# A change to a kernel

A Trainium2 kernel in raw Bass. Each change is traced through the code before it is run; then its result is given, and at the end why.

## The inputs

From the reference program:

~~~python
kernel_name = 'mk_xattn_ffn_d1_seqx_r4_6b61cf'
~~~

The reference program's inputs, by name, type and shape:

~~~text
x: float32 [16, 512, 256]
ctx_1024: float32 [16, 1601, 256]
mask_BxSxS2_ik1: int32 [16, 512, 1601]
L0_xattn_Wq: float32 [256, 256]
L0_xattn_bq: float32 [256]
L0_xattn_Wk: float32 [256, 256]
L0_xattn_bk: float32 [256]
L0_xattn_Wv: float32 [256, 256]
L0_xattn_bv: float32 [256]
L0_xattn_ln_gamma: float32 [256]
L0_xattn_ln_beta: float32 [256]
L0_ffn_wg: float32 [256, 8]
L0_ffn_w1: float32 [8, 256, 1024]
L0_ffn_b1: float32 [8, 1024]
L0_ffn_w2: float32 [8, 1024, 256]
L0_ffn_b2: float32 [8, 256]
~~~

## The kernel

This version passes the check below. Parts that the changes do not touch are left out, as marked.

~~~python
from contextlib import ExitStack
import concourse.bass as bass
from concourse import mybir
ALU = mybir.AluOpType
ACT = mybir.ActivationFunctionType
AX = mybir.AxisListType
F32 = mybir.dt.float32
F32R = mybir.dt.float32r
BF16 = mybir.dt.bfloat16
I32 = mybir.dt.int32
U32 = mybir.dt.uint32
P = 128
NB, SQ, D = 16, 512, 256
SK = 1601
KT = D // P
QT = SQ // P
NT = NB * QT
JF = SK // P
JR = SK - JF * P
JT = JF + 1
PIECES = [(0, 4), (4, 7), (7, 10), (10, JT)]
CH = 512
NC = (SK + CH - 1) // CH
CW = 2 * ((SK + 2 * NC - 1) // (2 * NC))
SKP = NC * CW
EXPERTS, HID = 8, 1024
TOKENS = NB * SQ
CAP = TOKENS // EXPERTS
ROW = D + 4
SCALE = 1.0 / float(D) ** 0.5
EPS = 1e-5
# ... lines 32 to 37 stand in the diff
        self.name = name
        self.first, self.loop_from, self.period, self.loops, self.last = first, loop_from, period, loops, last
    def run(self, eng, step):
        counts = [eng.alloc_register(f"{self.name}{n}") for n in range(3)]
# ... lines 42 to 48 left out
class At:
# ... lines 50 to 52 left out
    def value(self, f):
        v = f(self.t)
        if self.it is None:
            return v
        by = f(self.t + self.pipe.period) - v
        assert all(f(self.t + n * self.pipe.period) == v + n * by for n in range(self.pipe.loops))
        return v + self.it * by
    def count(self, f):
        v = self.value(f)
        assert not isinstance(v, int) or v > 0, "a wait for nothing"
        return v
# ... lines 64 to 71 left out
def tile_ok(t):
    return 0 <= t < NT
# ... lines 74 to 93 left out
def small_groups(t):
# ... lines 95 to 97 left out
        out.append(("places", b - 2))
    if tile_ok(t - 2):
        out.append(("value", t - 2))
    if tile_ok(t - 3):
# ... lines 102 to 108 stand in the diff
SETUP_SMALL = [("setup", 0)]
READ_BY_ACT = ("logits",)
SMALLS = SETUP_SMALL + [g for t in range(FIRST_STEP, LAST_STEP + 1) for g in small_groups(t)]
SMALL_NO = {g: n for n, g in enumerate(SMALLS)}
SMALL_READ = {g: n for n, g in enumerate(g for g in SMALLS if g[0] not in READ_BY_ACT)}
def nth(table, group, t0, per=1):
    kind, of, *rest = group
    def f(t):
        shift = (t - t0) // per
        return table[(kind, of + shift, *rest)] + 1
    return f
def attention(nc, dram, keep):
    with ExitStack() as ctx:
        def sb(name, shape, dt=F32):
            return ctx.enter_context(nc.sbuf_tensor(name, shape, dt))
        def sem(name):
            return ctx.enter_context(nc.semaphore(name))
        ident = keep["ident"]
        tri = sb("tri", [P, P], BF16)
        ones = sb("ones", [P, P], BF16)
# ... lines 129 to 135 stand in the diff
        mqk = sb("mqk", [P, KT, D])
        qbias = sb("qbias", [P, KT])
        kbias = sb("kbias", [P, D])
        bqk = sb("bqk", [P, 1])
        bkw = sb("bkw", [P, KT, P])
        kb_sum = sb("kb_sum", [P, QT])
# ... lines 142 to 163 stand in the diff
        negmax = sb("negmax", [P, 2])
# ... lines 165 to 171 stand in the diff
        bn1 = sb("bn1", [P, 6])
        mv1 = sb("mv1", [P, 2])
        ve1 = sb("ve1", [P, 1])
        rstd1 = sb("rstd1", [P, 1])
# ... lines 176 to 194 left out
        count = sb("count", [P, EXPERTS])
        countb = sb("countb", [P, EXPERTS], BF16)
        placed = sb("placed", [P, QT, EXPERTS])
# ... lines 198 to 201 left out
        slot = [sb(f"slot{n}", [P, QT], U32) for n in range(2)]
        blank = sb("blank", [P, ROW])
        scores = ctx.enter_context(nc.psum_tensor("scores", [P, NC, CH], F32))
        turn = [ctx.enter_context(nc.psum_tensor(f"turn{n}", [P, CH], F32)) for n in range(2)]
# ... lines 206 to 212 stand in the diff
                     "out_full attn_ready ctx_hi_done ctx_lo_done xres_beta "
                     "value_set bn1_set mv1_set var1 rstd1 scaled_set x1_done bn2_set mv2_set var2 rstd2 xn2_done "
                     "bnx_set mvx_set varx rstdx xnorm_done kb_sum_set "
                     "best_set below_set gates_done tied_set pick_set onehot_done added_set count_set countb_set "
                     "placed_set place_set base_set over_set part_set slot_ready gsum_set gate_done token_set token_next "
                     "store0 store1 scatter0 scatter1").split():
            S[name] = sem(name)
        MET = (S["consts"], 14)
        store_done = [S["store0"], S["store1"]]
        scatter_done = [S["scatter0"], S["scatter1"]]
        ctx_in_done = [S[f"ctx_in{n}"] for n in range(QT)]
        xres_in = [S[f"xres_in{n}"] for n in range(4)]
        x_v = dram["x"].rearrange("b (i p) d -> b p i d", p=P)
        ctx_v = dram["ctx"]
        mask_v = dram["mask"].rearrange("b (i p) k -> (b i) p k", p=P)
# ... lines 228 to 233 stand in the diff
        def piece_in(at, eng):
            loads = 2 if at.quarter == QT - 1 else 1
            eng.wait_ge(ctx_in_done[at.quarter], at.count(lambda t: 16 * loads * (t // QT + 2)))
        block = ctx.enter_context(nc.Block())
        @block.sync
        def _(sp):
            def load_piece(nb, q):
# ... lines 241 to 244 left out
                if j1 == JT:
                    sp.dma_start(ctx_in[0:JR, JF, :], ctx_v[nb, JF * P:SK, :]).then_inc(ctx_in_done[q], 16)
            for dst, src in ((wq, "wq"), (wk, "wk")):
                sp.dma_start(dst[:], dram[src].rearrange("(k p) n -> p k n", p=P)).then_inc(S["wqk_in"], 16)
            for dst, src in ((bq, "bq"), (bk, "bk")):
                sp.dma_start(dst[:], dram[src].rearrange("(k p) -> p k", p=P), allow_slow_non_contiguous=True) \
                    .then_inc(S["wqk_in"], 16)
            load_piece(0, 0)
            sp.dma_start(xb[:], x_v[0]).then_inc(S["x_in"], 16)
            for dst, src in ((wv, "wv"), (wg, "wg")):
                sp.dma_start(dst[:], dram[src].rearrange("(k p) n -> p k n", p=P)).then_inc(S["weights_in"], 16)
            for dst, src in ((bv_all, "bv"), (gamma_all, "gamma"), (beta_all, "beta")):
                sp.dma_start(dst[:], dram[src].partition_broadcast(P)).then_inc(S["bcast_in"], 16)
            for q in range(1, QT):
                load_piece(0, q)
            def step(at):
# ... lines 261 to 267 left out
                if tile_ok(t + 1):
# ... lines 269 to 272 left out
                    sp.dma_start(mask_in[:], mask_v[at.value(lambda t: t + 1)]).then_inc(S["mask_in"], 16)
                if tile_ok(t):
# ... lines 275 to 278 left out
                    sp.dma_start(xres[t % 4][:], x_t[at.value(lambda t: t)]).then_inc(xres_in[t % 4], 16)
                nb, q = (t - 2) // QT + 2, (t - 2) % QT
                if 0 < nb < NB:
                    turn_full, ctx_hi_done, ctx_lo_done = at.ahead(sp, nth(TURN_NO, ("ctx", nb - 1, 2 * q + 1), t, QT),
# ... lines 283 to 285 left out
                    sp.wait_ge(S["turn_full"], turn_full)
                    sp.wait_ge(S["ctx_hi_done"], ctx_hi_done)
                    sp.wait_ge(S["ctx_lo_done"], ctx_lo_done)
                    load_piece(at.value(lambda t: (t - 2) // QT + 2), q)
                if 0 < b + 2 < NB and r == 3:
                    kb_sum_set, = at.ahead(sp, lambda t: t // QT + 2)
# ... lines 292 to 297 stand in the diff
                    sp.dma_start(slots.rearrange("(c p n) w -> c p n w", c=2 * QT, p=P)[t],
                                 blank[:].unsqueeze(1).broadcast_to([P, TOKENS // P // (2 * QT), ROW])) \
                        .then_inc(S["blanks_out"], 16)
            ATTENTION.run(sp, step)
            for n in range(2):
                sp.wait_ge(store_done[n], 16 * NT // 2)
                sp.wait_ge(scatter_done[n], 16 * NT // 2)
        @block.gpsimd
        def _(pool):
            g = nc.gpsimd
            g.memset(ident[:], 0.0).then_inc(S["consts"], 1)
            g.memset(tri[:], 0.0).then_inc(S["consts"], 1)
            g.memset(ones[:], 1.0).then_inc(S["consts"], 1)
            g.memset(halves[:], -0.5).then_inc(S["consts"], 1)
            for n in range(2):
                g.memset(mask_add[n][:, SK:SKP], MASKED).then_inc(S["consts"], 1)
                for part in (ctxT_hi[n], ctxT_lo[n]):
                    g.memset(part[:, :, SK:SKP].bitcast(F32), 0.0).then_inc(S["consts"], 1)
            g.iota(rank[:], pattern=[[0, QT], [-1, EXPERTS]], base=EXPERTS, channel_multiplier=0,
                   allow_small_or_imprecise_dtypes=True).then_inc(S["consts"], 1)
            g.iota(token[:], pattern=[[P, QT]], base=0, channel_multiplier=1,
                   allow_small_or_imprecise_dtypes=True).then_inc(S["consts"], 1)
            pool.wait_ge(S["consts"], 12)
            g.affine_select(out=ident[:], in_=ident[:], compare_op=ALU.not_equal, fill=1.0, base=0,
                            pattern=[[-1, P]], channel_multiplier=1).then_inc(S["consts"], 1)
            g.affine_select(out=tri[:], in_=tri[:], compare_op=ALU.is_ge, fill=1.0, base=0,
                            pattern=[[-1, P]], channel_multiplier=1).then_inc(S["consts"], 1)
# ... lines 325 to 330 stand in the diff
                full = min(j1, JF)
                par = b % 2
                pool.wait_ge(S["ctx_hi_done"], at.count(lambda t: t + QT + 1))
                last = g.tensor_tensor(out=ctx_lo[par][:, j0:full, :], in0=ctx_in[:, j0:full, :],
                                       in1=ctx_hi[par][:, j0:full, :].bitcast(F32), op=ALU.subtract)
                if j1 == JT:
                    last = g.tensor_tensor(out=ctx_lo[par][0:JR, JF, :], in0=ctx_in[0:JR, JF, :],
                                           in1=ctx_hi[par][0:JR, JF, :].bitcast(F32), op=ALU.subtract)
                last.then_inc(S["ctx_lo_done"], 1)
            def step(at):
# ... lines 341 to 352 left out
                if batch_ok(b - 2):
# ... lines 354 to 361 left out
                    if t == 2 * QT:
                        pool.wait_ge(S["blanks_out"], 2 * QT * 16)
                    for i in range(QT) if b - 2 == NB - 1 else SCATTERED[r]:
# ... lines 365 to 368 left out
                if batch_ok(b + 1):
                    low_part(at, b + 1, r)
                if tile_ok(t - 1):
# ... lines 372 to 377 stand in the diff
            a = nc.scalar
            def evac(at, group, t0, per, out, in_, **kw):
                act.wait_ge(S["turn_full"], at.count(nth(TURN_NO, group, t0, per)))
                a.activation(out, in_, kw.pop("func", ACT.Copy), **kw).then_inc(S["turn_evac"], 1)
            def ctx_high(at, i):
                par = (at.batch + 1) % 2
                g = ("ctx", at.batch + 1, i)
                keys = piece_keys(i // 2)
                evac(at, g, at.t, QT, ctxT_hi[par][:, i % 2, keys], turn[TURN_NO[g] % 2][:, 0:keys.stop - keys.start])
# ... lines 387 to 392 stand in the diff
                    for c in range(NC):
                        g = ("probs", t - 1, c)
                        bank = turn[TURN_NO[g] % 2]
                        if c < NC - 1:
                            dst, src = probsT_hi[:, 4 * c:4 * c + 4, :].rearrange("p j q -> p (j q)"), bank[:]
                        else:
                            dst, src = probsT_hi[0:JR, JF, :], bank[0:JR, 0:P]
                        evac(at, g, t, 1, dst, src)
                if batch_ok(b + 1):
# ... lines 402 to 408 stand in the diff
                                 accum_out=rowsum[:, t % 2:t % 2 + 1]).then_inc(S["exp_done"], 1)
                if batch_ok(b + 1):
                    par = (b + 1) % 2
# ... lines 412 to 414 left out
                    last = a.activation(ctx_hi[par][:, j0:full, :], ctx_in[:, j0:full, :], ACT.Copy)
                    if j1 == JT:
                        last = a.activation(ctx_hi[par][0:JR, JF, :], ctx_in[0:JR, JF, :], ACT.Copy)
                    last.then_inc(S["ctx_hi_done"], 1)
# ... lines 419 to 423 left out
                if tile_ok(t - 1):
                    act.wait_ge(S["sum_inv"], at.count(lambda t: t))
                    act.wait_ge(S["out_full"], at.count(lambda t: t))
                    a.activation(attn[:], outp[:, 0:D], ACT.Copy, scale=rsum[:, (t - 1) % 2:(t - 1) % 2 + 1]) \
                        .then_inc(S["attn_ready"], 1)
                if tile_ok(t - 3):
                    act.wait_ge(S["small_full"], at.count(nth(SMALL_NO, ("logits", t - 3), t)))
# ... lines 431 to 434 left out
                if batch_ok(b + 1):
                    if r == 1:
                        for k in range(KT):
                            g = ("xn", b + 1, k)
                            evac(at, g, t, QT, xnT[:, k, :], turn[TURN_NO[g] % 2][:])
                    if r == 2:
                        for m in range(KT):
                            g = ("qk", b + 1, m)
                            evac(at, g, t, QT, qkT_hi[par][:, m, :], turn[TURN_NO[g] % 2][:],
                                 func=ACT.Identity, bias=qbias[:, m:m + 1])
                if batch_ok(b - 1) and r == 2:
# ... lines 446 to 451 stand in the diff
            v = nc.vector
            TT, TS, STT = v.tensor_tensor, v.tensor_scalar, v.scalar_tensor_tensor
            dve.wait_ge(S["consts"], 14)
            dve.wait_ge(S["blank_set"], 3)
            v.memset(count[:], 0.0).then_inc(S["count_set"], 1)
            dve.wait_ge(S["wqk_in"], 64)
# ... lines 458 to 460 left out
            dve.wait_ge(S["small_full"], 1)
            v.tensor_copy(qbias[:], small[:, 0:KT])
            v.tensor_copy(kbias[:], small[:, D:2 * D])
            v.tensor_copy(bqk[:], small[:, KT:KT + 1]).then_inc(S["small_read"], 1)
            dve.wait_ge(S["small_read"], 1)
            dve.wait_ge(S["bcast_in"], 48)
            def low(at, group, t0, per, out, psum, hi, bias=None):
                dve.wait_ge(S["turn_evac"], at.count(nth(TURN_NO, group, t0, per)))
                if bias is None:
                    ins = TT(out=out, in0=psum, in1=hi.bitcast(F32), op=ALU.subtract)
                else:
                    ins = STT(out=out, in0=psum, scalar=bias, in1=hi.bitcast(F32), op0=ALU.add, op1=ALU.subtract)
                ins.then_inc(S["turn_low"], 1)
# ... lines 474 to 492 left out
            def step(at):
# ... lines 494 to 528 left out
                if tile_ok(t):
                    o = t % 2
                    scores_full, mask_ready = at.ahead(dve, lambda t: t + 1,
                        lambda t: t + 1)
                    dve.wait_ge(*MET)
                    dve.wait_ge(S["scores_full"], scores_full)
# ... lines 535 to 541 left out
                    STT(out=fullmax[:, o:o + 1], in0=rowmax[:, o:o + 1], scalar=SCALE, in1=kb,
                        op0=ALU.mult, op1=ALU.add).then_inc(S["max_full"], 1)
                    dve.wait_ge(S["max_full"], at.count(lambda t: t + 1))
                    TT(out=negmax[:, o:o + 1], in0=kb, in1=fullmax[:, o:o + 1], op=ALU.subtract) \
# ... lines 546 to 551 stand in the diff
                        dve.wait_ge(S["turn_full"], at.count(nth(TURN_NO, ("xn2", t - 4, 0), t)))
                    dve.wait_ge(S["rstd2"], at.count(lambda t: t - 2))
                    TS(xn2[:], row[k][:, i, 0:D], mv2[:, 0:1], row[k][:, i, D + 1:D + 2], ALU.subtract, ALU.mult) \
                        .then_inc(S["xn2_done"], 1)
# ... lines 556 to 559 left out
                if tile_ok(t - 2):
                    dve.wait_ge(S["small_full"], at.count(nth(SMALL_NO, ("value", t - 2), t)))
                    TT(out=value[:], in0=small[:, D:2 * D], in1=bv_all[:], op=ALU.add).then_inc(S["small_read"], 1)
                    dve.wait_ge(S["small_read"], at.count(nth(SMALL_READ, ("value", t - 2), t)))
                    v.bn_stats(bn1[:], value[:]).then_inc(S["bn1_set"], 1)
                if batch_ok(b + 1):
# ... lines 566 to 584 left out
                    if r == 2:
                        turned, = at.ahead(dve, nth(TURN_NO, ("xn", b + 1, 1), t, QT))
                        dve.wait_ge(*MET)
                        dve.wait_ge(S["turn_full"], turned)
# ... lines 589 to 592 left out
                        last.then_inc(S["kb_sum_set"], 1)
                        dve.wait_ge(S["kb_sum_set"], at.count(lambda t: t // QT + 2))
# ... lines 595 to 597 left out
                if tile_ok(t - 2):
# ... lines 599 to 604 left out
                    STT(out=scaled[:], in0=value[:], scalar=mv1[:, 0:1], in1=gamma_all[:],
                        op0=ALU.subtract, op1=ALU.mult).then_inc(S["scaled_set"], 1)
# ... lines 607 to 616 left out
            def router(at):
# ... lines 618 to 622 left out
                TT(out=below[:], in0=logits[:], in1=wide(best[:]), op=ALU.subtract).then_inc(S["below_set"], 1)
# ... lines 624 to 662 left out
        def _(pe):
            mm = nc.tensor.matmul
# ... lines 665 to 677 left out
            def small_free(at, group, t0, per=1):
                before = SMALLS[SMALL_NO[group] - 1]
                def prior(t):
                    g = SMALLS[nth(SMALL_NO, group, t0, per)(t) - 2]
                    assert g[0] == before[0]
                    return g[1] + 1 if g[0] in READ_BY_ACT else SMALL_READ[g] + 1
                pe.wait_ge(S["logits_read" if before[0] in READ_BY_ACT else "small_read"], at.count(prior))
            def three(out, w_hi, w_lo, m_hi, m_lo, first, last):
                mm(out, w_hi, m_hi, start=first, stop=False)
                mm(out, w_hi, m_lo, start=False, stop=False)
                return mm(out, w_lo, m_hi, start=False, stop=last)
# ... lines 689 to 711 left out
            def score_chunk(at, c):
# ... lines 713 to 726 left out
                if c == NC - 1:
                    last.then_inc(S["scores_full"], 1)
            def probs_turn(at, c):
# ... lines 730 to 737 left out
                last.then_inc(S["turn_full"], 1)
            def attend(at, j0, j1):
                t = at.t
                par = (t - 1) // QT % 2
                if j0 == 0:
                    if tile_ok(t - 2):
                        pe.wait_ge(S["attn_ready"], at.count(lambda t: t - 1))
                    if (t - 1) % QT == 0:
                        pe.wait_ge(S["ctx_lo_done"], at.count(lambda t: (t - 1) + QT))
                for j in range(j0, j1):
                    n = P if j < JF else JR
                    if j % 4 == 0:
                        pe.wait_ge(S["turn_low"], at.count(nth(SPLITS, ("probs", t - 1, j // 4), t)))
                    last = three(outp[:, 0:D], probsT_hi[0:n, j, :], probsT_lo[0:n, j, :],
                                 ctx_hi[par][0:n, j, :], ctx_lo[par][0:n, j, :], j == 0, j == JT - 1)
                if j1 == JT:
                    last.then_inc(S["out_full"], 1)
            def ctx_turn(at, i):
# ... lines 756 to 761 left out
                last.then_inc(S["turn_full"], 1)
            def step(at):
# ... lines 764 to 776 left out
                if batch_ok(b - 1) and r == 3:
# ... lines 778 to 781 left out
                    flat = lambda a: a.rearrange("p i e -> p (i e)")
# ... lines 783 to 787 left out
                    mm(region, ones[:], countb[:].unsqueeze(1).broadcast_to([P, QT, EXPERTS]), start=False, stop=True) \
                        .then_inc(S["small_full"], 1)
                if tile_ok(t - 2):
                    pe.wait_ge(S["attn_ready"], at.count(lambda t: t - 1))
                    bank = turn_bank(at, ("attn", t - 2, 0), t, 1)
                    for k in range(KT):
                        last = nc.tensor.transpose(bank[:, k * P:k * P + P], attn[:, k * P:k * P + P], ident[:])
                    last.then_inc(S["turn_full"], 1)
                if tile_ok(t - 1):
# ... lines 797 to 808 stand in the diff
                    for k in range(KT):
                        last = nc.tensor.transpose(bank[:, k * P:k * P + P], xn2[:, k * P:k * P + P], ident[:])
# ... lines 811 to 816 stand in the diff
                    attend(at, 10, JT)
                if tile_ok(t - 3):
                    pe.wait_ge(S["turn_evac"], at.count(nth(TURN_NO, ("xn2", t - 3, 0), t)))
                    small_free(at, ("logits", t - 3), t)
                    for k in range(KT):
                        last = mm(small[:, 0:EXPERTS], xn2T[:, k, :], wg[:, k, :], start=(k == 0), stop=(k == KT - 1))
                    last.then_inc(S["small_full"], 1)
                if batch_ok(b + 1):
                    if r == 1:
                        pe.wait_ge(S["xnorm_done"], at.count(lambda t: t // QT + 2))
                        for k in range(KT):
                            bank = turn_bank(at, ("xn", b + 1, k), t, QT)
                            for i in range(QT):
                                last = nc.tensor.transpose(bank[:, i * P:i * P + P], xb[:, i, k * P:k * P + P],
                                                           ident[:])
                            last.then_inc(S["turn_full"], 1)
                    if r == 2:
                        pe.wait_ge(S["turn_evac"], at.count(nth(TURN_NO, ("xn", b + 1, 1), t, QT)))
                        for m in range(KT):
                            bank = turn_bank(at, ("qk", b + 1, m), t, QT)
                            for k in range(KT):
                                last = mm(bank[:], mqk[:, k, m * P:m * P + P], xnT[:, k, :],
# ... lines 839 to 844 stand in the diff
SG = 512
GROUPS = CAP // SG
ST = SG // P
# ... lines 848 to 853 stand in the diff
            return ctx.enter_context(nc.sbuf_tensor(name, shape, dt))
# ... lines 855 to 866 stand in the diff
        rows = [sb(f"rows{n}", [P, ST, ROW]) for n in range(2)]
        token_of = [sb(f"token_of{n}", [P, ST], U32) for n in range(2)]
        xn = sb("xn", [P, ST, D])
        xT_hi = [sb(f"xT_hi{n}", [P, KT, SG], F32R) for n in range(2)]
        xT_lo = [sb(f"xT_lo{n}", [P, KT, SG], F32R) for n in range(2)]
# ... lines 872 to 874 left out
        base = [sb(f"base{n}", [P, ST, D]) for n in range(2)]
        gate_of = [sb(f"gate_of{n}", [P, ST]) for n in range(2)]
        result = [sb(f"result{n}", [P, ST, D]) for n in range(2)]
        hps = [ctx.enter_context(nc.psum_tensor(f"hps{n}", [P, SG], F32)) for n in range(2)]
# ... lines 879 to 888 stand in the diff
        slots_v = dram["slots"].rearrange("(g p n) w -> g p n w", g=EXPERTS * GROUPS, p=P)
        w1_v = dram["w1"].rearrange("e (k p) h -> e p k h", p=P)
        w2_v = dram["w2"].rearrange("e (h p) n -> e p h n", p=P)
# ... lines 892 to 908 stand in the diff
                    count, = at.ahead(sp, lambda n: ST * (g_of(n) - 1))
                    sp.wait_ge(*MET)
                    sp.wait_ge(S["base_set"], count)
                sp.dma_start(rows[g % 2][:], slots_v[at.value(g_of)]).then_inc(rows_in[g % 2], 16)
            def step(at):
                n = at.t
                g, hb = n // HB, n % HB
# ... lines 916 to 923 stand in the diff
                    load(at, w1_in, w1_v, S["w1_arrived"], S["w1_lo_set"], lambda n: n // PER + 1)
                if hb == 2 and group_ok(g + 2):
                    load_rows(at, lambda n: n // HB + 2)
                if new_expert and n % PER == LAG:
                    load(at, w2_in, w2_v, S["w2_arrived"], S["w2_lo_set"], lambda n: n // PER + 1)
            EXPERT_PIPE.run(sp, step)
            for n in range(2):
                sp.wait_ge(out_done[n], 16 * ST * EXPERTS * GROUPS // 2)
        @block.gpsimd
        def _(pool):
            g_ = nc.gpsimd
            def step(at):
                n = at.t
                grp, hb = n // HB, n % HB
                if refresh_ok(n):
                    blk = slice(hb * P, hb * P + P)
                    pool.wait_ge(S["w1_hi_set"], at.count(refreshed))
                    g_.tensor_tensor(out=w1_lo[:, :, blk], in0=w1_in[:, :, blk], in1=w1_hi[:, :, blk].bitcast(F32),
                                     op=ALU.subtract).then_inc(S["w1_lo_set"], 1)
                if refresh_ok(n - LAG):
                    b2 = (n - LAG) % HB
                    pool.wait_ge(S["w2_hi_set"], at.count(lambda n: refreshed(n - LAG)))
                    g_.tensor_tensor(out=w2_lo[:, b2, :], in0=w2_in[:, b2, :], in1=w2_hi[:, b2, :].bitcast(F32),
                                     op=ALU.subtract).then_inc(S["w2_lo_set"], 1)
                if group_ok(grp - 1) and hb in (LAG, LAG + 1):
                    k = (grp - 1) % 2
                    for s in ((0, 1), (2, 3))[hb - LAG]:
                        count, = at.ahead(pool, lambda n: ST * (n // HB - 1) + s + 1)
                        pool.wait_ge(*MET)
                        pool.wait_ge(S["result_set"], count)
# ... lines 954 to 959 left out
        def _(act):
            a = nc.scalar
            def step(at):
                n = at.t
                grp, hb = n // HB, n % HB
                if group_ok(grp + 1) and hb >= HB - KT:
                    k = hb - (HB - KT)
                    act.wait_ge(S["x_turned"], at.count(lambda n: KT * (n // HB + 1) + k + 1))
                    a.activation(xT_hi[(grp + 1) % 2][:, k, :], xps[k][:], ACT.Copy).then_inc(S["x_hi"], 1)
                if unit_ok(n):
                    act.wait_ge(S["hid_set"], at.count(lambda n: n + 1))
                    a.activation(hid_hi[n % 4][:], hid[n % 4][:], ACT.Copy).then_inc(S["hid_hi_set"], 1)
                if refresh_ok(n):
                    blk = slice(hb * P, hb * P + P)
                    act.wait_ge(S["w1_arrived"], at.count(lambda n: 16 * (n // PER + 2)))
                    if n >= 0:
                        act.wait_ge(S["hid_full"], at.count(lambda n: n + 1))
                    a.activation(w1_hi[:, :, blk], w1_in[:, :, blk], ACT.Copy).then_inc(S["w1_hi_set"], 1)
                if refresh_ok(n - LAG):
                    b2 = (n - LAG) % HB
                    act.wait_ge(S["w2_arrived"], at.count(lambda n: 16 * ((n - LAG) // PER + 2)))
                    if n - LAG >= 0:
                        act.wait_ge(S["hid_used"], at.count(lambda n: n - LAG + 1))
                    a.activation(w2_hi[:, b2, :], w2_in[:, b2, :], ACT.Copy).then_inc(S["w2_hi_set"], 1)
            EXPERT_PIPE.run(act, step)
        @block.vector
        def _(dve):
            v = nc.vector
            TT, TS, STT = v.tensor_tensor, v.tensor_scalar, v.scalar_tensor_tensor
            dve.wait_ge(S["b1_full"], 1)
            v.tensor_copy(b1_t[:], xps[0][:, 0:EXPERTS * HB]).then_inc(S["b1_set"], 1)
            dve.wait_ge(S["b1_set"], 1)
            def step(at):
                n = at.t
                grp, hb = n // HB, n % HB
                if group_ok(grp - 1) and hb == LAG:
# ... lines 996 to 1010 stand in the diff
                    if n >= 4:
                        dve.wait_ge(S["hid_used"], at.count(lambda n: n - 3))
                    TS(hid[n % 4][:], hps[n % 2][:], b1_t[:, bass.ds(col, 1)], 0.0, ALU.add, ALU.max) \
                        .then_inc(S["hid_set"], 1)
                if unit_ok(n - 1):
                    dve.wait_ge(S["hid_hi_set"], at.count(lambda n: n))
                    j = (n - 1) % 4
                    TT(out=hid_lo[j][:], in0=hid[j][:], in1=hid_hi[j][:].bitcast(F32), op=ALU.subtract) \
                        .then_inc(S["hid_lo_set"], 1)
                k = grp % 2
                if group_ok(grp) and hb < 2:
                    if n == 0:
                        dve.wait_ge(S["b2_in"], 16)
                    if hb == 0:
                        if grp >= 2:
                            dve.wait_ge(out_done[k], at.count(lambda n: 16 * ST * (n // HB // 2)))
                        v.tensor_copy(token_of[k][:], rows[k][:, :, D + 3]).then_inc(S["token_of_set"], 1)
                        v.tensor_copy(gate_of[k][:], rows[k][:, :, D + 2]).then_inc(S["token_of_set"], 1)
                    e = at.value(lambda n: n // PER)
                    for s in ((0, 1), (2, 3))[hb]:
                        STT(out=base[k][:, s, :], in0=b2_all[:, bass.ds(e, 1), :].rearrange("p o d -> p (o d)"),
                            scalar=rows[k][:, s, D + 2:D + 3], in1=rows[k][:, s, 0:D],
                            op0=ALU.mult, op1=ALU.add).then_inc(S["base_set"], 1)
                if group_ok(grp + 1) and hb == HB - KT - 3:
                    k = (grp + 1) % 2
                    dve.wait_ge(rows_in[k], at.count(lambda n: 16 * ((n // HB + 1) // 2 + 1)))
                    if grp >= 0:
                        dve.wait_ge(S["x_turned"], at.count(lambda n: KT * (n // HB + 1)))
# ... lines 1039 to 1041 left out
                    last.then_inc(S["xn_set"], 1)
            EXPERT_PIPE.run(dve, step)
        @block.tensor
        def _(pe):
            mm = nc.tensor.matmul
            def three(out, w_hi, w_lo, m_hi, m_lo, first, last):
                mm(out, w_hi, m_hi, start=first, stop=False)
                mm(out, w_hi, m_lo, start=False, stop=False)
                return mm(out, w_lo, m_hi, start=False, stop=last)
            pe.wait_ge(S["b1_in"], 16)
            nc.tensor.transpose(xps[0][:, 0:EXPERTS * HB], b1_in[:], ident[0:EXPERTS * HB, 0:EXPERTS * HB]) \
                .then_inc(S["b1_full"], 1)
            pe.wait_ge(S["b1_set"], 1)
            def step(at):
                n = at.t
                grp, hb = n // HB, n % HB
                if unit_ok(n):
                    if hb == 0:
                        pe.wait_ge(S["x_lo"], at.count(lambda n: KT * (n // HB + 1)))
                    if grp % 2 == 0:
                        pe.wait_ge(S["w1_lo_set"], at.count(lambda n: n // PER * HB + n % HB + 1))
                    if n >= 2:
                        pe.wait_ge(S["hid_set"], at.count(lambda n: n - 1))
# ... lines 1065 to 1068 left out
                    last.then_inc(S["hid_full"], 1)
                if group_ok(grp + 1) and HB - KT - 1 <= hb < HB - 1:
                    k = hb - (HB - KT - 1)
                    if k == 0:
                        pe.wait_ge(S["xn_set"], at.count(lambda n: n // HB + 2))
                        if grp >= 0:
                            pe.wait_ge(S["x_lo"], at.count(lambda n: KT * (n // HB + 1)))
                    for i in range(ST):
                        last = nc.tensor.transpose(xps[k][:, i * P:i * P + P], xn[:, i, k * P:k * P + P], ident[:])
                    last.then_inc(S["x_turned"], 1)
                u = n - LAG
                if unit_ok(u):
                    ub = u % HB
                    if u // HB % 2 == 0:
                        pe.wait_ge(S["w2_lo_set"], at.count(lambda n: (n - LAG) // PER * HB + (n - LAG) % HB + 1))
                    pe.wait_ge(S["hid_lo_set"], at.count(lambda n: n - LAG + 1))
                    for s in range(ST):
                        if ub == 0 and u >= HB:
                            pe.wait_ge(S["result_set"], at.count(lambda n: ST * ((n - LAG) // HB - 1) + s + 1))
# ... lines 1088 to 1101 stand in the diff
        "L0_xattn_Wv", "L0_xattn_bv", "L0_xattn_ln_gamma", "L0_xattn_ln_beta", "L0_ffn_wg", "L0_ffn_w1",
        "L0_ffn_b1", "L0_ffn_w2", "L0_ffn_b2"]
def kernel(**inputs):
    import numpy as _np
# ... lines 1106 to 1117 left out
~~~

## The check

Each version is built for the chip and then run in the instruction-level simulator with its race detector on. The run must end, and the outputs must be finite and agree with the reference within bounds. A version can fail by a data race, a semaphore race, a deadlock, NaN or inf, wrong values, a read of memory that it has not written, or a refusal by the build. The simulator fills memory that was never written with NaN and refuses most reads of bytes that still belong to an earlier tile.

## Change 1, to the kernel above

~~~diff
--- before.py
+++ after.py
@@ -32,6 +32,7 @@
 MASKED = -1e30
 NOWHERE = 65536.0
 SCATTERED = [(0, 1), (2,), (3,), ()]
+W1_STEP = NT - QT
 FIRST_STEP, LAST_STEP = -QT, NT + QT
 class Pipeline:
     def __init__(self, name, first, loop_from, period, loops, last):
@@ -102,7 +103,7 @@
         out.append(("logits", t - 3))
     return out
 SETUP_TURNS = [("setup", 0, n) for n in range(3)]
-SPLIT_KINDS = ("probs", "ctx", "qk")
+SPLIT_KINDS = ("probs", "ctx", "attn", "qk")
 TURNS = SETUP_TURNS + [g for t in range(FIRST_STEP, LAST_STEP + 1) for g in turn_groups(t)]
 TURN_NO = {g: n for n, g in enumerate(TURNS)}
 SPLITS = {g: n for n, g in enumerate(g for g in TURNS if g[0] in SPLIT_KINDS)}
@@ -129,7 +130,8 @@
         halves = sb("halves", [P, QT])
         rank = sb("rank", [P, QT, EXPERTS])
         token = sb("token", [P, QT])
-        wv = sb("wv", [P, KT, D])
+        wv_hi = sb("wv_hi", [P, KT, D], F32R)
+        wv_lo = sb("wv_lo", [P, KT, D], F32R)
         wg = sb("wg", [P, KT, EXPERTS])
         bq = sb("bq", [P, KT])
         bk = sb("bk", [P, KT])
@@ -142,22 +144,23 @@
         bv_all = sb("bv_all", [P, D])
         gamma_all = sb("gamma_all", [P, D])
         beta_all = sb("beta_all", [P, D])
-        ctx_in = sb("ctx_in", [P, JT, D])
-        ctx_hi = [sb(f"ctx_hi{n}", [P, JT, D], F32R) for n in range(2)]
-        ctx_lo = [sb(f"ctx_lo{n}", [P, JT, D], F32R) for n in range(2)]
-        ctxT_hi = [sb(f"ctxT_hi{n}", [P, KT, SKP], F32R) for n in range(2)]
-        ctxT_lo = [sb(f"ctxT_lo{n}", [P, KT, SKP], F32R) for n in range(2)]
-        xb = sb("xb", [P, QT, D])
-        xnT = sb("xnT", [P, KT, SQ])
+        ctx_in = keep["ctx_in"]
+        ctx_hi = [keep["ctx_hi0"], sb("ctx_hi1", [P, JT, D], F32R)]
+        ctx_lo = [keep["ctx_lo0"], sb("ctx_lo1", [P, JT, D], F32R)]
+        ctxT_hi = [keep["ctxT_hi0"], sb("ctxT_hi1", [P, KT, SKP], F32R)]
+        ctxT_lo = [keep["ctxT_lo0"], sb("ctxT_lo1", [P, KT, SKP], F32R)]
+        xb = keep["x_room"][:, 0, :].rearrange("p (i d) -> p i d", i=QT)
+        xnT = keep["x_room"][:, 1, :].rearrange("p (k q) -> p k q", k=KT)
         qkT_hi = [sb(f"qkT_hi{n}", [P, KT, SQ], F32R) for n in range(2)]
         qkT_lo = [sb(f"qkT_lo{n}", [P, KT, SQ], F32R) for n in range(2)]
+        w1_in, w2_in, w1_hi, w1_lo, w2_hi, w2_lo = weight_places(keep)
         kb16 = [sb(f"kb16_{n}", [P, QT]) for n in range(2)]
         mask_in = sb("mask_in", [P, SK], I32)
         mask_add = [sb(f"mask_add{n}", [P, SKP], BF16) for n in range(2)]
         probs = sb("probs", [P, SKP])
         probsT_hi = sb("probsT_hi", [P, JT, P], F32R)
         probsT_lo = sb("probsT_lo", [P, JT, P], F32R)
-        wq, wk = (probs[:, n * KT * D:(n + 1) * KT * D].rearrange("p (k n) -> p k n", k=KT) for n in range(2))
+        wq, wk, wv = (probs[:, n * KT * D:(n + 1) * KT * D].rearrange("p (k n) -> p k n", k=KT) for n in range(3))
         wq_t, wk_t = (xnT[:, n, :].rearrange("p (k n) -> p k n", k=KT) for n in range(2))
         rowmax = sb("rowmax", [P, 2])
         fullmax = sb("fullmax", [P, 2])
@@ -165,7 +168,8 @@
         rowsum = sb("rowsum", [P, 2])
         rsum = sb("rsum", [P, 2])
         attn = sb("attn", [P, D])
-        attnT = sb("attnT", [P, KT, P])
+        attnT_hi = sb("attnT_hi", [P, KT, P], F32R)
+        attnT_lo = sb("attnT_lo", [P, KT, P], F32R)
         xres = [sb(f"xres{n}", [P, D]) for n in range(4)]
         value = sb("value", [P, D])
         scaled = sb("scaled", [P, D])
@@ -206,7 +210,7 @@
         outp = ctx.enter_context(nc.psum_tensor("outp", [P, CH], F32))
         small = ctx.enter_context(nc.psum_tensor("small", [P, CH], F32))
         S = {}
-        for name in ("consts wqk_in weights_in bcast_in blank_set blanks_out "
+        for name in ("consts wqk_in weights_in wv_hi_set wv_lo_set bcast_in blank_set blanks_out "
                      "turn_full turn_evac turn_low small_full small_read logits_read setup_done "
                      "x_in ctx_in0 ctx_in1 ctx_in2 ctx_in3 mask_in xres_in0 xres_in1 xres_in2 xres_in3 "
                      "scores_full mask_ready max_raw max_full max_neg exp_done sum_inv "
@@ -228,6 +232,9 @@
         x_t = dram["x"].rearrange("b (i p) d -> (b i) p d", p=P)
         out_t = dram["out"].rearrange("b (i p) d -> (b i) p d", p=P)
         slots = dram["slots"]
+        w1_v = dram["w1"].rearrange("e (k p) h -> e p k h", p=P)
+        w2_v = dram["w2"].rearrange("e (h p) n -> e p h n", p=P)
+        W = keep["weights_sems"]
         def piece_keys(q):
             j0, j1 = PIECES[q]
             return slice(j0 * P, min(j1 * P, SK))
@@ -292,6 +299,15 @@
                     sp.wait_ge(*MET)
                     sp.wait_ge(S["kb_sum_set"], kb_sum_set)
                     sp.dma_start(xb[:], x_v[at.value(lambda t: t // QT + 2)]).then_inc(S["x_in"], 16)
+                if t == W1_STEP:
+                    sp.wait_ge(S["turn_full"], TURN_NO[("ctx", NB - 1, 2 * QT - 1)] + 1)
+                    sp.wait_ge(S["ctx_hi_done"], NT)
+                    sp.wait_ge(S["ctx_lo_done"], NT)
+                    sp.dma_start(w1_in, w1_v[0]).then_inc(W["w1_arrived"], 16)
+                if t == W1_STEP + 1:
+                    sp.wait_ge(S["turn_full"], TURN_NO[("qk", NB - 1, KT - 1)] + 1)
+                    sp.wait_ge(S["kb_sum_set"], NB)
+                    sp.dma_start(w2_in, w2_v[0]).then_inc(W["w2_arrived"], 16)
                 if 0 <= t < 2 * QT:
                     if t == 0:
                         sp.wait_ge(S["blank_set"], 3)
@@ -325,6 +341,9 @@
             g.memset(blank[:, 0:D + 3], 0.0).then_inc(S["blank_set"], 1)
             g.memset(blank[:, D + 3:ROW], NOWHERE).then_inc(S["blank_set"], 1)
             g.memset(countb[:], 0.0).then_inc(S["blank_set"], 1)
+            pool.wait_ge(S["wv_hi_set"], 1)
+            g.tensor_tensor(out=wv_lo[:], in0=wv[:], in1=wv_hi[:].bitcast(F32), op=ALU.subtract) \
+                .then_inc(S["wv_lo_set"], 1)
             pool.wait_ge(S["bcast_in"], 48)
             def low_part(at, b, r):
                 j0, j1 = PIECES[r]
@@ -372,6 +391,14 @@
                     pool.wait_ge(xres_in[(t - 1) % 4], at.count(lambda t: 16 * ((t - 1) // 4 + 1)))
                     g.tensor_tensor(out=xres[(t - 1) % 4][:], in0=xres[(t - 1) % 4][:], in1=beta_all[:],
                                     op=ALU.add).then_inc(S["xres_beta"], 1)
+                if t == W1_STEP + 2:
+                    pool.wait_ge(W["w1_hi_set"], HB)
+                    g.tensor_tensor(out=w1_lo, in0=w1_in, in1=w1_hi.bitcast(F32), op=ALU.subtract) \
+                        .then_inc(W["w1_lo_set"], HB)
+                if t == W1_STEP + 3:
+                    pool.wait_ge(W["w2_hi_set"], HB)
+                    g.tensor_tensor(out=w2_lo, in0=w2_in, in1=w2_hi.bitcast(F32), op=ALU.subtract) \
+                        .then_inc(W["w2_lo_set"], HB)
             ATTENTION.run(pool, step)
         @block.scalar
         def _(act):
@@ -387,6 +414,8 @@
             for n, dst in enumerate((wq_t, wk_t, mqk)):
                 act.wait_ge(S["turn_full"], n + 1)
                 a.activation(dst[:].rearrange("p k n -> p (k n)"), turn[n % 2][:], ACT.Copy).then_inc(S["turn_evac"], 1)
+            act.wait_ge(S["weights_in"], 32)
+            a.activation(wv_hi[:], wv[:], ACT.Copy).then_inc(S["wv_hi_set"], 1)
             def step(at):
                 t, b, r = at.t, at.batch, at.quarter
                 if tile_ok(t - 1):
@@ -402,7 +431,7 @@
                     ctx_high(at, 2 * r)
                 if tile_ok(t - 2):
                     g = ("attn", t - 2, 0)
-                    evac(at, g, t, 1, attnT[:].rearrange("p k q -> p (k q)"), turn[TURN_NO[g] % 2][:, 0:KT * P])
+                    evac(at, g, t, 1, attnT_hi[:].rearrange("p k q -> p (k q)"), turn[TURN_NO[g] % 2][:, 0:KT * P])
                 if tile_ok(t):
                     act.wait_ge(S["max_neg"], at.count(lambda t: t + 1))
                     a.activation(probs[:], probs[:], ACT.Exp, bias=negmax[:, t % 2:t % 2 + 1], scale=SCALE,
@@ -446,6 +475,14 @@
                     act.wait_ge(S["below_set"], at.count(lambda t: t // QT))
                     a.activation(gates[:].rearrange("p i e -> p (i e)"), below[:].rearrange("p i e -> p (i e)"),
                                  ACT.Exp).then_inc(S["gates_done"], 1)
+                if t == W1_STEP + 1:
+                    act.wait_ge(W["w1_arrived"], 16)
+                    act.wait_ge(S["scores_full"], NT - QT)
+                    a.activation(w1_hi, w1_in, ACT.Copy).then_inc(W["w1_hi_set"], HB)
+                if t == W1_STEP + 2:
+                    act.wait_ge(W["w2_arrived"], 16)
+                    act.wait_ge(S["out_full"], NT - QT)
+                    a.activation(w2_hi, w2_in, ACT.Copy).then_inc(W["w2_hi_set"], HB)
             ATTENTION.run(act, step)
         @block.vector
         def _(dve):
@@ -546,6 +583,10 @@
                         .then_inc(S["max_neg"], 1)
                 if batch_ok(b + 1):
                     ctx_low(at, 2 * r)
+                if tile_ok(t - 2):
+                    g = ("attn", t - 2, 0)
+                    flat = lambda a: a.rearrange("p k q -> p (k q)")
+                    low(at, g, t, 1, flat(attnT_lo[:]), turn[TURN_NO[g] % 2][:, 0:KT * P], flat(attnT_hi[:]))
                 if tile_ok(t - 3):
                     k, i = (t - 3) // QT % 2, (t - 3) % QT
                     if tile_ok(t - 4):
@@ -797,12 +838,6 @@
                     attend(at, 4, 6)
                 if tile_ok(t - 1):
                     attend(at, 6, 8)
-                if tile_ok(t - 2):
-                    pe.wait_ge(S["turn_evac"], at.count(nth(TURN_NO, ("attn", t - 2, 0), t)))
-                    small_free(at, ("value", t - 2), t)
-                    for k in range(KT):
-                        last = mm(small[:, D:2 * D], attnT[:, k, :], wv[:, k, :], start=(k == 0), stop=(k == KT - 1))
-                    last.then_inc(S["small_full"], 1)
                 if tile_ok(t - 3):
                     pe.wait_ge(S["xn2_done"], at.count(lambda t: t - 2))
                     bank = turn_bank(at, ("xn2", t - 3, 0), t, 1)
@@ -811,6 +846,13 @@
                     last.then_inc(S["turn_full"], 1)
                 if tile_ok(t - 1):
                     attend(at, 8, 10)
+                if tile_ok(t - 2):
+                    pe.wait_ge(S["turn_low"], at.count(nth(SPLITS, ("attn", t - 2, 0), t)))
+                    small_free(at, ("value", t - 2), t)
+                    for k in range(KT):
+                        last = three(small[:, D:2 * D], attnT_hi[:, k, :], attnT_lo[:, k, :],
+                                     wv_hi[:, k, :], wv_lo[:, k, :], k == 0, k == KT - 1)
+                    last.then_inc(S["small_full"], 1)
                 if batch_ok(b + 1):
                     ctx_turn(at, 2 * r + 1)
                 if tile_ok(t - 1):
@@ -839,6 +881,7 @@
                                           start=(k == 0), stop=(k == KT - 1))
                             last.then_inc(S["turn_full"], 1)
             pe.wait_ge(S["weights_in"], 32)
+            pe.wait_ge(S["wv_lo_set"], 1)
             ATTENTION.run(pe, step)
 LAG = 2
 HB = HID // P
@@ -848,6 +891,12 @@
 UNITS = EXPERTS * GROUPS * HB
 PER = GROUPS * HB
 EXPERT_PIPE = Pipeline("experts", -HB, PER, PER, EXPERTS - 2, UNITS + LAG + 1)
+WEIGHTS_SEMS = "w1_arrived w2_arrived w1_hi_set w1_lo_set w2_hi_set w2_lo_set".split()
+def weight_places(keep):
+    w2_in = keep["x_room"][:].rearrange("p s (h n) -> p (s h) n", n=D)
+    w1_in = keep["ctx_in"][:, 0:KT * HID // D, :].rearrange("p (k a) d -> p k (a d)", k=KT)
+    return (w1_in, w2_in, keep["ctxT_hi0"][:, :, 0:HID], keep["ctxT_lo0"][:, :, 0:HID],
+            keep["ctx_hi0"][:, 0:HB, :], keep["ctx_lo0"][:, 0:HB, :])
 def experts(nc, dram, keep):
     with ExitStack() as ctx:
         def sb(name, shape, dt=F32):
@@ -855,12 +904,7 @@
         def sem(name):
             return ctx.enter_context(nc.semaphore(name))
         ident = keep["ident"]
-        w1_in = sb("w1_in", [P, KT, HID])
-        w2_in = sb("w2_in", [P, HB, D])
-        w1_hi = sb("w1_hi", [P, KT, HID], F32R)
-        w1_lo = sb("w1_lo", [P, KT, HID], F32R)
-        w2_hi = sb("w2_hi", [P, HB, D], F32R)
-        w2_lo = sb("w2_lo", [P, HB, D], F32R)
+        w1_in, w2_in, w1_hi, w1_lo, w2_hi, w2_lo = weight_places(keep)
         b1_in = sb("b1_in", [EXPERTS * HB, P])
         b1_t = sb("b1_t", [P, EXPERTS * HB])
         b2_all = sb("b2_all", [P, EXPERTS, D])
@@ -879,10 +923,11 @@
         xps = [ctx.enter_context(nc.psum_tensor(f"xps{n}", [P, SG], F32)) for n in range(KT)]
         acc = [ctx.enter_context(nc.psum_tensor(f"acc{n}", [P, SG], F32)) for n in range(ST)]
         S = {}
-        for name in ("w1_arrived w2_arrived b1_in b2_in b1_full b1_set rows_in0 rows_in1 xn_set token_of_set "
-                     "w1_hi_set w1_lo_set w2_hi_set w2_lo_set x_turned x_hi x_lo hid_full hid_set hid_hi_set hid_lo_set "
-                     "hid_used base_set result_set out0 out1").split():
+        for name in ("b1_in b2_in b1_full b1_set rows_in0 rows_in1 xn_set token_of_set "
+                     "x_turned x_hi x_lo hid_full hid_set hid_hi_set hid_lo_set "
+                     "hid_used acc_full base_set result_set out0 out1").split():
             S[name] = sem("e_" + name)
+        S.update(keep["weights_sems"])
         MET = (S["b1_in"], 16)
         rows_in = [S["rows_in0"], S["rows_in1"]]
         out_done = [S["out0"], S["out1"]]
@@ -892,17 +937,17 @@
         out_rows = dram["out"].rearrange("b q d -> (b q) d")
         unit_ok = lambda n: 0 <= n < UNITS
         group_ok = lambda g: 0 <= g < EXPERTS * GROUPS
-        refresh_ok = lambda n: n >= -HB and n // HB % 2 == 1 and 0 <= n // PER + 1 < EXPERTS
+        refresh_ok = lambda n: n >= 0 and n // HB % 2 == 1 and 0 <= n // PER + 1 < EXPERTS
         refreshed = lambda n: (n // PER + 1) * HB + n % HB + 1
         block = ctx.enter_context(nc.Block())
         @block.sync
         def _(sp):
             def load(at, dst, src, arrived, used, e_of):
-                if e_of(at.t) > 0:
+                if True:
                     count, = at.ahead(sp, lambda n: HB * e_of(n))
                     sp.wait_ge(*MET)
                     sp.wait_ge(used, count)
-                sp.dma_start(dst[:], src[at.value(e_of)]).then_inc(arrived, 16)
+                sp.dma_start(dst, src[at.value(e_of)]).then_inc(arrived, 16)
             def load_rows(at, g_of):
                 g = g_of(at.t)
                 if g >= 2:
@@ -916,8 +961,6 @@
                 if n == -HB:
                     load_rows(at, lambda n: 0)
                     sp.dma_start(b1_in[:], dram["b1"].rearrange("e (h p) -> (e h) p", p=P)).then_inc(S["b1_in"], 16)
-                    load(at, w1_in, w1_v, S["w1_arrived"], S["w1_lo_set"], lambda n: 0)
-                    load(at, w2_in, w2_v, S["w2_arrived"], S["w2_lo_set"], lambda n: 0)
                     sp.dma_start(b2_all[:], dram["b2"].partition_broadcast(P)).then_inc(S["b2_in"], 16)
                 new_expert = n >= 0 and n // PER + 1 < EXPERTS
                 if new_expert and n % PER == 0:
@@ -996,15 +1039,13 @@
                     k = (grp - 1) % 2
                     dve.wait_ge(S["token_of_set"], at.count(lambda n: 2 * (n // HB)))
                     dve.wait_ge(S["base_set"], at.count(lambda n: ST * (n // HB)))
-                    dve.wait_ge(S["hid_used"], at.count(lambda n: n // HB * HB))
                     for s in range(ST):
+                        if s < ST - 1:
+                            dve.wait_ge(S["acc_full"], at.count(lambda n: (ST - 1) * (n // HB - 1) + s + 1))
+                        else:
+                            dve.wait_ge(S["hid_used"], at.count(lambda n: n // HB * HB))
                         STT(out=result[k][:, s, :], in0=acc[s][:, 0:D], scalar=gate_of[k][:, s:s + 1],
                             in1=base[k][:, s, :], op0=ALU.mult, op1=ALU.add).then_inc(S["result_set"], 1)
-                if group_ok(grp + 1) and hb >= HB - KT:
-                    k = hb - (HB - KT)
-                    dve.wait_ge(S["x_hi"], at.count(lambda n: KT * (n // HB + 1) + k + 1))
-                    TT(out=xT_lo[(grp + 1) % 2][:, k, :], in0=xps[k][:], in1=xT_hi[(grp + 1) % 2][:, k, :].bitcast(F32),
-                       op=ALU.subtract).then_inc(S["x_lo"], 1)
                 if unit_ok(n):
                     dve.wait_ge(S["hid_full"], at.count(lambda n: n + 1))
                     col = at.value(lambda n: n // PER * HB + n % HB)
@@ -1088,14 +1129,20 @@
                         q = slice(s * P, s * P + P)
                         last = three(acc[s][:, 0:D], hid_hi[u % 4][:, q], hid_lo[u % 4][:, q],
                                      w2_hi[:, ub, :], w2_lo[:, ub, :], ub == 0, ub == HB - 1)
+                        if ub == HB - 1 and s < ST - 1:
+                            last.then_inc(S["acc_full"], 1)
                     last.then_inc(S["hid_used"], 1)
             EXPERT_PIPE.run(pe, step)
 def build(nc, x, ctx_in, mask, wq, bq, wk, bk, wv, bv, gamma, beta, wg, w1, b1, w2, b2, out):
     dram = dict(x=x, ctx=ctx_in, mask=mask, wq=wq, bq=bq, wk=wk, bk=bk, wv=wv, bv=bv, gamma=gamma, beta=beta,
                 wg=wg, w1=w1, b1=b1, w2=w2, b2=b2, out=out,
                 slots=nc.dram_tensor("slots", [TOKENS, ROW], F32, kind="Internal").ap())
-    with nc.sbuf_tensor("ident", [P, P], F32) as ident:
-        keep = {"ident": ident}
+    with ExitStack() as ctx:
+        keep = {name: ctx.enter_context(nc.sbuf_tensor(name, shape, dt)) for name, shape, dt in (
+            ("ident", [P, P], F32), ("ctx_in", [P, JT, D], F32), ("x_room", [P, 2, QT * D], F32),
+            ("ctx_hi0", [P, JT, D], F32R), ("ctx_lo0", [P, JT, D], F32R),
+            ("ctxT_hi0", [P, KT, SKP], F32R), ("ctxT_lo0", [P, KT, SKP], F32R))}
+        keep["weights_sems"] = {name: ctx.enter_context(nc.semaphore(name)) for name in WEIGHTS_SEMS}
         attention(nc, dram, keep)
         experts(nc, dram, keep)
 _INS = ["x", "ctx_1024", "mask_BxSxS2_ik1", "L0_xattn_Wq", "L0_xattn_bq", "L0_xattn_Wk", "L0_xattn_bk",
~~~

### Trace

1. Hunks in order.
 - `W1_STEP = NT - QT`, which is 60.
 - `SPLIT_KINDS` gains "attn", which renumbers `SPLITS` and hence the `turn_low` counts.
 - `wv` becomes `wv_hi`, `wv_lo` plus a view in `probs`.
 - `ctx_in`, parity-0 `ctx_hi/lo`, parity-0 `ctxT_hi/lo`, `xb` and `xnT` move to `keep`; the expert weights become views of those.
 - `attnT` becomes `attnT_hi` and `attnT_lo`.
 - New semaphores `wv_hi_set`, `wv_lo_set`.
 - SP loads expert 0's w1 and w2 at steps 60 and 61.
 - Pool forms `wv_lo`, and at steps 62 and 63 `w1_lo` and `w2_lo`.
 - ScalarE forms `wv_hi`, `attnT_hi`, `w1_hi` (step 61) and `w2_hi` (step 62).
 - VectorE adds a `low` for attn.
 - TensorE moves the value product later and triples it; it also waits for `wv_lo_set`.
 - Experts: places and semaphores from `keep`, `refresh_ok` from n >= 0, initial weight loads removed, `acc_full` added, and the VectorE block that writes `xT_lo` removed.
 - `build` allocates `keep`.

2. Space and views. `probs` holds SKP = 4 * 402 = 1608 floats; three views take 3 * 512 = 1536, so `wv` fits. `x_room` is 2 * 1024 floats, the old `xb` and `xnT`. `w1_in` takes 8 of 13 ctx rows, 2048 floats. The `ctxT_hi0[:, :, 0:HID]` view needs 1024 of 1608 columns. `w2_hi` takes 8 of 13 rows. Experts keep about 72 KiB where the six weight tiles took 48 KiB. The growth there is about 24 KiB; a full expert total cannot be formed from the printed lines, but the visible tiles (rows, xT, base, result, b2) are far from 208 KiB.

3. Is `wv` overwritten in `probs` before it is split? ScalarE waits `weights_in` 32 and increments `wv_hi_set`; Pool waits for that, reads `wv`, and increments `wv_lo_set`; TensorE waits `wv_lo_set` 1 before `ATTENTION.run`. The tile-0 softmax waits `scores_full` from TensorE, hence comes after both reads. Ordered.

4. Does Pool's new wait close a cycle in setup? Its producer is ScalarE after three `turn_full` waits, which TensorE's setup supplies. Pool's constants and all three `blank_set` increments precede the new wait, so VectorE's opening waits are fed. No cycle in the printed lines.

5. attn split. ScalarE's `evac` fills `attnT_hi` and bumps `turn_evac`; VectorE's `low` waits for that count and writes `attnT_lo`; TensorE waits `turn_low` at `("attn", t - 2, 0)`. VectorE places it after `ctx_low(at, 2 * r)`; the order in `turn_groups` is left out. Both operands of the product are F32R and have writers. The value product now stands after the xn2 transposes but still before logits, agreeing with the places, value, logits order of `small_groups`. The xn2 transposes wait on `xn2_done`, which VectorE makes after the attn `low`, and that needs only ScalarE's evacuation; no cycle shows.

6. Weight loads at 60. `w1_in` overwrites `ctx_in`: SP waits the last ctx turn of batch 15, `ctx_hi_done` 64 and `ctx_lo_done` 64; the piece counts t + QT + 1 reach 64 at t = 59. `w1_hi` overwrites `ctxT_hi0`, whose last batch is 14 (even); `scores_full` 60 covers tiles 0 to 59. `w2_hi` overwrites `ctx_hi0`; `out_full` 60 covers the same tiles. `w2_in` overwrites `xb` and `xnT`: the qk turn of batch 15 and `kb_sum_set` 16 stand before it. Pool's `w1_lo` and `w2_lo` follow the hi semaphores, so they inherit these orders.

7. Expert counts. `w1_lo_set` starts at 8 through the increment of HB; TensorE wants 1 to 8 in group 0. A refresh at n = 8 (grp 1) for expert 1 waits `w1_arrived` 32: 16 from step 60 plus 16 from the load at n = 0. `load` is now called only with e_of >= 1, so the dropped test alters nothing. Consistent.

8. `acc_full` gets 3 per group; VectorE wants 3 * (grp - 1) + s + 1 for s = 0 to 2 and `hid_used` for s = 3. At grp 1 the wanted values are 1, 2, 3 and 8. Matmuls start and complete in program order by the Trainium skill's TensorE page, so the tallies are sound.

9. Removed VectorE block. It held the wait on `x_hi`, the write `TT(out=xT_lo[(grp + 1) % 2][:, k, :], ...)` and `.then_inc(S["x_lo"], 1)`. Is there another producer of `x_lo`? The hunk goes from 15 lines to 13, and the next header goes from 1088 to 1129, an offset of 41: exactly 43 less 2. So nothing was inserted between. Earlier expert hunks show no `xT_lo`. ScalarE's printed step raises `x_hi`, not `x_lo`. The unprinted Pool lines 954 to 959 are unchanged, and Pool has no access to PSUM, where `xps` lies. Unprinted lines 1039 to 1041 sit in the xn block, also unchanged; one producer of KT increments per group was already complete in the passing version, since TensorE counts `KT * (n // HB + 1)`.

10. Consumers remain: `if hb == 0: pe.wait_ge(S["x_lo"], at.count(lambda n: KT * (n // HB + 1)))`. Trip n = -8 to -1: grp = -1, TensorE transposes at hb 5 and 6, and the `if grp >= 0` wait is skipped; ScalarE raises `x_hi` to 2 at hb 6 and 7. Trip n = 0: `unit_ok(0)`, hb = 0, the wait is for `x_lo` >= 2, and the value is 0. TensorE stops. `hid_full` stays 0, so VectorE stops at `hid_full` 1 in step 0, ScalarE at `hid_set` 1, and SP's final `out_done` waits never pass. Later trips are never reached. The attention part finishes first and offers no rescue.

11. Would the missing write show first as a read of unwritten `xT_lo`? The hid matmuls that read it stand behind the wait that never passes, so the read is not reached.

12. Weighing. The new reuse of ctx and x memory is closed by the waits of step 6; the setup split by `wv_lo_set`. The fault that is certain on every schedule is the `x_lo` wait at n = 0 with no increment left. The forecast is a hang at the start of the expert phase.

Verdict before the run: it deadlocks (chance of passing: 2 in 100).

### Result

The version deadlocked.

~~~text
DeadlockException: Deadlock detected!
simulate(): machine quiescent with 32 timeline(s) still parked — deadlock:
  core 0 I-7130: parked on SemWait { wait: SyncWait { sync_type: semaphore, id: 201, ant_name: Some("e_base_set"), wait_mode: sem_ge_imm, wait_value: Some(4), wait_reg: None }, receive_overhead_ns: 0 }
  core 0 I-7191: parked on SemWait { wait: SyncWait { sync_type: semaphore, id: 102, ant_name: Some("w1_hi_set"), wait_mode: sem_ge_imm, wait_value: Some(9), wait_reg: None }, receive_overhead_ns: 35 }
  core 0 I-7434: parked on SemWait { wait: SyncWait { sync_type: semaphore, id: 196, ant_name: Some("e_hid_set"), wait_mode: sem_ge_imm, wait_value: Some(1), wait_reg: None }, receive_overhead_ns: 8 }
[cut]
~~~

## Trying a fix

Steps 9 and 10 found this. The printed waits fit: `e_hid_set` 1 is ScalarE at n = 0, `w1_hi_set` 9 Pool at n = 8, `e_base_set` 4 SP at n = 2. The rest is cut. The repair must restore the `xT_lo` write and its `x_lo` increment.

~~~diff
--- before.py
+++ after.py
@@ -1047,4 +1047,9 @@
                         STT(out=result[k][:, s, :], in0=acc[s][:, 0:D], scalar=gate_of[k][:, s:s + 1],
                             in1=base[k][:, s, :], op0=ALU.mult, op1=ALU.add).then_inc(S["result_set"], 1)
+                if group_ok(grp + 1) and hb >= HB - KT:
+                    k = hb - (HB - KT)
+                    dve.wait_ge(S["x_hi"], at.count(lambda n: KT * (n // HB + 1) + k + 1))
+                    TT(out=xT_lo[(grp + 1) % 2][:, k, :], in0=xps[k][:], in1=xT_hi[(grp + 1) % 2][:, k, :].bitcast(F32),
+                       op=ALU.subtract).then_inc(S["x_lo"], 1)
                 if unit_ok(n):
                     dve.wait_ge(S["hid_full"], at.count(lambda n: n + 1))
~~~

VectorE again writes both halves of `xT_lo` at hb 6 and 7, so `x_lo` reaches 2 before TensorE's wait at n = 0, and 2 more per group. The place is the one that passed before, so no new cycle arises and no space is added. The risk is a fault the hang hid: the `acc_full` counts, or expert 1's refresh of the shared weight places. Both counts agree on paper, so a pass is likely. Chance of passing: 88 in 100.

The patched version passed the check.

The pass confirms that nothing else in the change hangs, races or gives wrong values in the simulator; the patched version was not run on a chip. The patch cures the fault: both the data in `xT_lo` and the count in `x_lo` come back, at the block's former place in the step. It gives up no part of the change but the removal of that block. The `acc_full` counts and expert 1's refresh, which the forecast held as risks, passed together with the rest rather than in a run of their own.

## Why change 1 failed

The rule comes from the code: a wait for a count that nothing produces never ends, and a chip would hang too. Before the change, VectorE's block made one `x_lo` increment for each of the KT halves at hb 6 and 7, ahead of the group that reads them. The same increment also told TensorE that `xT_lo` was written, so a repair by the count alone would have been wrong.

The trace in hindsight. The forecast of a hang was right, and steps 9 and 10 decided it. Step 9's words "from 15 lines to 13, and the next header goes from 1088 to 1129, an offset of 41: exactly 43 less 2" are right: 1129 - 1088 = 41, and that hunk opens at offset 43. Step 10's "Later trips are never reached" is too broad: it holds for TensorE, VectorE and ScalarE, but the message shows SP parked at n = 2 and Pool at n = 8. The order in `turn_groups`, which step 5 could not see, stays unprinted; the pass of the patched version shows only that it raises no fault in the simulator.

To carry over. When a change removes a block from an engine's step, list the semaphores it incremented and the data it wrote, and look for every remaining wait on the ones and every remaining read of the others. A wait whose count the remaining increments never reach hangs the kernel, and a read whose writer is gone needs another writer.
